# A change to a kernel

A Trainium2 kernel in raw Bass. Each change is traced through the code before it is run; then its result is given, and at the end why.

## The inputs

The reference program's inputs, by name, type and shape:

~~~text
x: float32 [8, 256, 128]
ctx_1024: float32 [8, 256, 128]
L0_attn_W_qkv: float32 [384, 128]
L0_attn_b_qkv: float32 [384]
L0_attn_W_out: float32 [128, 128]
L0_attn_b_out: float32 [128]
L0_xattn_Wq: float32 [128, 128]
L0_xattn_bq: float32 [128]
L0_xattn_Wk: float32 [128, 128]
L0_xattn_bk: float32 [128]
L0_xattn_Wv: float32 [128, 128]
L0_xattn_bv: float32 [128]
L0_ffn_scores: float32 [512, 8]
L0_ffn_expert_weights: float32 [512, 2]
L0_ffn_top_experts: int32 [512, 2]
L0_ffn_w1: float32 [128, 1024]
L0_ffn_w2: float32 [1024, 128]
L1_attn_W_qkv: float32 [384, 128]
L1_attn_b_qkv: float32 [384]
L1_xattn_Wq: float32 [128, 128]
L1_xattn_bq: float32 [128]
L1_xattn_Wk: float32 [128, 128]
L1_xattn_bk: float32 [128]
L1_xattn_Wv: float32 [128, 128]
L1_xattn_bv: float32 [128]
L1_xattn_Wo: float32 [128, 128]
L1_xattn_bo: float32 [128]
L1_ffn_routing_token: float32 [128]
L1_ffn_gamma_l: float32 [128]
L1_ffn_w1_l: float32 [64, 128]
L1_ffn_b1_l: float32 [64]
L1_ffn_w2_l: float32 [128, 64]
L1_ffn_b2_l: float32 [128]
L1_ffn_gamma_h: float32 [128]
L1_ffn_w1_h: float32 [512, 128]
L1_ffn_b1_h: float32 [512]
L1_ffn_w2_h: float32 [128, 512]
L1_ffn_b2_h: float32 [128]
~~~

## The kernel

This version passes the check below. Parts that the changes do not touch are left out, as marked.

~~~python
import concourse.bass as bass
from concourse import mybir
from contextlib import ExitStack
import numpy as np
fp32 = mybir.dt.float32
bf16 = mybir.dt.bfloat16
int32 = mybir.dt.int32
ALU = mybir.AluOpType
ACT = mybir.ActivationFunctionType
AX = mybir.AxisListType
B, S, D = 8, 256, 128
P = 128
NT = S // P
H, DH = 16, 8
HP = H // 2
ROWS = P // 2
MAXROW = ROWS - 2
UW = DH + 1
TERMS = ((0, 0), (0, 1), (0, 2), (1, 0), (1, 1), (2, 0))
STACKED = 16 * 2 * len(TERMS)
G = 4
NG = H // G
EPS = 1e-5
L = 4
FT = 4
NF = 8
NC = 5
KEFF = 144.0
TOPK = 128
JUST_BELOW = -1e-37
# ... lines 31 to 37 stand in the diff
FIRST = (0, 1, B)
AHEAD = 2
AHEAD_C = 3
SELF = (0, 2)
def build(nc, t):
    ctx = ExitStack()
    with ctx:
        def sb(name, shape, dt=fp32):
            return ctx.enter_context(nc.sbuf_tensor(name + "_sb", shape, dt))
        def ps(name, shape, dt=fp32):
            return ctx.enter_context(nc.psum_tensor(name, shape, dt))
        def sem(name):
            return ctx.enter_context(nc.semaphore(name))
        x_all = sb("x_all", [P, B * NT, D])
# ... lines 52 to 71 left out
        v_aug = sb("v_aug", [P, 4, NT, H, 32])
        negmax = sb("negmax", [P, 2, NT, H], bf16)
# ... lines 74 to 76 left out
        den_inv = sb("den_inv", [P, H, 2])
        o_tok = sb("o_tok", [P, 2, NT, D])
        oT = sb("oT", [P, 2, S])
        k_ctx = sb("k_ctx", [P, B * S])
# ... lines 81 to 88 left out
        causal = sb("causal", [P, P])
        f_stats = sb("f_stats", [P, FT, 6])
        f_mv = sb("f_mv", [P, FT, 2])
        f_rstd = sb("f_rstd", [P, FT])
        f_xn = sb("f_xn", [P, FT, D])
        f_xnT = sb("f_xnT", [P, FT * P])
        f_hT = probT[:, :, :, :].rearrange("p h t q -> p (h t q)").rearrange("p (f q) -> p f q", f=NF)
        f_w1 = sb("f_w1", [P, NF, P])
        f_w2 = sb("f_w2", [P, NF, D])
        f_ew = sb("f_ew", [P, FT, 2])
        f_wsum = sb("f_wsum", [P, FT])
        route = sb("route", [P, D])
        s_raw = sb("s_raw", [P, B, NT])
# ... lines 102 to 107 stand in the diff
        z_rstd = sb("z_rstd", [P, B, NT])
        s_junk = sb("s_junk", [P, D])
        rnorm = sb("rnorm", [P, B, NT])
        xr_scale = sb("xr_scale", [P, B, NT])
        xr = sb("xr", [P, 2, NT, D])
        xrT = sb("xrT", [P, B * S])
        d_w1 = sb("d_w1", [P, NC, P])
        d_b1 = sb("d_b1", [P, NC])
        d_w2 = sb("d_w2", [P, NC, D])
        d_b2 = sb("d_b2", [P, 2, D])
        gamma = sb("gamma", [P, 2])
        late = sb("late", [P, 8 * NC * P + 9 * S])
        stack_free = late[:, :]
        d_hT = stack_free[:, 0:8 * NC * P].rearrange("p (u f q) -> p u f q", u=2, f=NC)
        heavy = ctxT[:, :].rearrange("p (t d) -> p t d", d=D)
# ... lines 123 to 144 left out
        s1_ps = [ps(f"s1_ps{i}", [P, NT, S]) for i in range(3)]
        s2_ps = [ps(f"s2_ps{i}", [P, NT, S]) for i in range(2)]
        pv_ps = [ps("pv_ps", [P, 2, S]), s1_ps[2]]
# ... lines 148 to 150 left out
        x_in = [sem(f"x_in{i}") for i in range(4)]
        w_in, w_cross_in, w_rest_in, b_rest_in = sem("w_in"), sem("w_cross_in"), sem("w_rest_in"), sem("b_rest_in")
        ctx_in = [sem(f"ctx_in{i}") for i in range(2)]
        kv_psum, kv_copied, v_ctx_ready = sem("kv_psum"), sem("kv_copied"), sem("v_ctx_ready")
        ones_ready, stack_clear = sem("ones_ready"), sem("stack_clear")
        filled = [sem(f"filled{i}") for i in range(3)]
        v_aug_ready, pool_const = sem("v_aug_ready"), sem("pool_const")
        stats_ready, mv_ready, rstd_step, rstd_ready, xn_ready = (
            sem("stats_ready"), sem("mv_ready"), sem("rstd_step"), sem("rstd_ready"), sem("xn_ready"))
        xnT_psum, xnT_ready, qk_psum, qk_ready = sem("xnT_psum"), sem("xnT_ready"), sem("qk_psum"), sem("qk_ready")
        part1_ready, rest_ready, parts_ready = sem("part1_ready"), sem("rest_ready"), sem("parts_ready")
        v_psum, v_ready = sem("v_psum"), sem("v_ready")
        bv_ready, fold_psum, bias_folded = sem("bv_ready"), sem("fold_psum"), sem("bias_folded")
        stacked, first_keys = [sem(f"stacked{i}") for i in range(3)], sem("first_keys")
        s1_psum, max_ready, maxT_psum, maxT_ready = sem("s1_psum"), sem("max_ready"), sem("maxT_psum"), sem("maxT_ready")
        max_in = [[sem(f"max_in{i}{hf}") for hf in range(2)] for i in range(3)]
        s2_psum, exp_ready, pv_psum, uT_ready = sem("s2_psum"), sem("exp_ready"), sem("pv_psum"), sem("uT_ready")
        u_psum, inv_ready, o_ready = sem("u_psum"), sem("inv_ready"), sem("o_ready")
        oT_psum, oT_ready, y_psum = sem("oT_psum"), sem("oT_ready"), sem("y_psum")
        biased, x_ready = sem("biased"), sem("x_ready")
        causal_step = sem("causal_step")
        sc_psum, mask_step, negmax1_ready, bias_ready, prob_ready = (
            sem("sc_psum"), sem("mask_step"), sem("negmax1_ready"), sem("bias_ready"), sem("prob_ready"))
        probT_psum, probT_ready, o1_psum, inv1_ready, x_mid = (
            sem("probT_psum"), sem("probT_ready"), sem("o1_psum"), sem("inv1_ready"), sem("x_mid"))
        f_in, f_stats_ready, f_mv_ready, f_rstd_ready, f_xn_ready = (
            sem("f_in"), sem("f_stats_ready"), sem("f_mv_ready"), sem("f_rstd_ready"), sem("f_xn_ready"))
        f_xnT_psum, f_xnT_ready, f_h_psum, f_h_ready, f_y_psum, f_wsum_ready, f_x = (
            sem("f_xnT_psum"), sem("f_xnT_ready"), sem("f_h_psum"), sem("f_h_ready"), sem("f_y_psum"), sem("f_wsum_ready"), sem("f_x"))
# ... lines 180 to 185 stand in the diff
        shift_step, pick_step, score_step = sem("shift_step"), sem("pick_step"), sem("score_step")
        s_row_psum, s_row_ready, chain, shifted_ready, e_ready = (
            sem("s_row_psum"), sem("s_row_ready"), sem("chain"), sem("shifted_ready"), sem("e_ready"))
        weight_ready, w_psum, w_ready, x_final = (
            sem("weight_ready"), sem("w_psum"), sem("w_ready"), sem("x_final"))
        out_done = [sem(f"out_done{i}") for i in range(4)]
        block = ctx.enter_context(nc.Block())
        MANY = (0, B)
        def wait_stacked(eng, n):
            if n == 0:
                eng.wait_ge(first_keys, STACKED // 2)
            eng.wait_ge(stacked[n % 3], STACKED * (n // 3 + 1) - (STACKED // 2 if n % 3 == 0 else 0))
        def has(n, lo):
            return lo <= n < lo + B
# ... lines 200 to 222 left out
        def last_tiles(b):
            return tiles(3 * B + b)
# ... lines 225 to 231 left out
        def up_bank(c):
            return (s1_ps if c < NC else s2_ps)[c % 2][:, :, :].rearrange("p t q -> p (t q)")
        def heavy_bank(b):
            return s1_ps[b % 2][:, 0, :].rearrange("p (t d) -> p t d", d=D)
        def light_bank(b):
            return (prep_ps, out_ps2)[b % 2][:, 0, :].rearrange("p (t d) -> p t d", d=D)
# ... lines 238 to 252 left out
        def _(sp):
            def load_x(c):
                tiles = slice(4 * c, 4 * c + 4)
                sp.dma_start(x_all[:, tiles, :], t["x"].rearrange("b (t p) d -> p (b t) d", p=P)[:, tiles, :]).then_inc(x_in[c], 16)
            def load_b_vo(ls, landed):
                sp.dma_start(b_vo[:, ls, :, :].rearrange("p l w d -> p (l w d)"),
                             t["b_vo"][ls].rearrange("l w d -> (l w d)").partition_broadcast(P)).then_inc(landed, 16)
            load_x(0)
            sp.dma_start(w_att[:, 0:1, :, :], t["w_att"][0:1].rearrange("l w p d -> p l w d")).then_inc(w_in, 16)
            sp.dma_start(b_qkv[:, :, :], t["b_qkv"]).then_inc(w_in, 16)
            load_b_vo(slice(0, 1), w_in)
            sp.dma_start(w_att[:, 1:2, :, :], t["w_att"][1:2].rearrange("l w p d -> p l w d")).then_inc(w_cross_in, 16)
            def fill_stack(s3):
                sp.wait_ge(stack_clear, s3 + 1)
                sp.dma_start(max_rows(s3, 1), one_rows[:, :].unsqueeze(1).broadcast_to([2, HP, S])).then_inc(filled[s3], 16)
            load_x(1)
            sp.wait_ge(ones_ready, 1)
# ... lines 270 to 272 left out
            def load_for_later(i):
                if i in (-2, -1):
                    load_x(i + 4)
                if i == 0:
                    sp.dma_start(w_att[:, 2:L, :, :], t["w_att"][2:L].rearrange("l w p d -> p l w d")).then_inc(w_rest_in, 16)
                if i == 3:
                    sp.dma_start(f_w1[:, :, :], t["f_w1"]).then_inc(f_in, 16)
                    sp.dma_start(f_ew[:, :, :], t["f_ew"]).then_inc(f_in, 16)
                if i == 4:
                    sp.dma_start(f_w2[:, :, :], t["f_w2"]).then_inc(f_in, 16)
                if i == 5:
                    for dst, name in ((d_w1[:, :, :], "d_w1"), (d_b1[:, :], "d_b1"), (gamma[:, :], "gamma")):
                        sp.dma_start(dst, t[name]).then_inc(d_in, 16)
                if i == 6:
                    sp.dma_start(d_w2[:, :, :], t["d_w2"]).then_inc(d_in, 16)
                    sp.dma_start(d_b2[:, :, :].rearrange("p l d -> p (l d)"), t["d_b2"].rearrange("l d -> (l d)").partition_broadcast(P)).then_inc(d_in, 16)
                    sp.dma_start(route[:, :], t["route"].partition_broadcast(P)).then_inc(d_in, 16)
            def load_stack(n):
                u, s3 = n % 2, n % 3
                sp.wait_ge(parts_ready, n + 1)
                if n >= 3:
                    sp.wait_ge(s2_psum, H * (n - 2))
                for r, (jq, jk) in enumerate(TERMS):
                    for a, j in ((0, jq),) if n == 0 else ((0, jq), (1, jk)):
                        sp.dma_start(stack[r::DH, s3, a], parts[:, u, a, j, :]).then_inc(stacked[s3], 16)
            for lo in MANY:
                for i in range(lo - 3, lo + B):
                    if has(i + 3, lo):
# ... lines 301 to 306 stand in the diff
                sp.dma_start(t["out"].rearrange("b (t p) d -> p (b t) d", p=P)[:, two, :], x_all[:, two, :]).then_inc(out_done[c], 16)
            for c in range(4):
                sp.wait_ge(out_done[c], 16)
        @block.gpsimd
        def _(pool):
            pool.memset(ident[:, :], 0.0).then_inc(pool_const, 1)
            pool.memset(minus_half[:, :], -0.5).then_inc(pool_const, 1)
            pool.wait_ge(pool_const, 2)
            pool.affine_select(out=ident[:, :], in_=ident[:, :], compare_op=ALU.not_equal, fill=1.0, base=0,
                               pattern=[[-1, P]], channel_multiplier=1).then_inc(pool_const, 1)
            pool.wait_ge(pool_const, 3)
            pool.tensor_copy(ident_bf[:, :], ident[:, :]).then_inc(pool_const, 1)
# ... lines 319 to 331 left out
            def add_bias(m):
# ... lines 333 to 336 left out
                x2 = x_all[:, tiles(n), :]
# ... lines 338 to 347 left out
            def mask_of_ranks():
                pool.memset(rank_mask[:, :, :], 0.0).then_inc(mask_ready, 1)
                pool.wait_ge(mask_ready, 1)
                for k in range(NT):
                    pool.affine_select(out=rank_mask[:, k, :], in_=rank_mask[:, k, :], compare_op=ALU.is_ge, fill=JUST_BELOW,
                                       base=-k * P, pattern=[[1, S]], channel_multiplier=-1).then_inc(mask_ready, 1)
                    pool.wait_ge(mask_ready, 2 * k + 2)
                    pool.affine_select(out=rank_mask[:, k, :], in_=rank_mask[:, k, :], compare_op=ALU.not_equal, fill=NEVER_ABOVE,
                                       base=-k * P, pattern=[[1, S]], channel_multiplier=-1).then_inc(mask_ready, 1)
            def z_norms(b):
# ... lines 358 to 364 left out
                pool.tensor_tensor(s_tok[:, b, :], s_raw[:, b, :], rs, ALU.mult).then_inc(s_tok_ready, 1)
# ... lines 366 to 374 left out
            def light_bias_(b):
                if b == 0:
                    pool.wait_ge(d_in, 96)
                pool.wait_ge(xr_ready, b + 1)
                x2 = x_all[:, last_tiles(b), :]
                pool.tensor_tensor(x2, x2, d_b2[:, 1:2, :].broadcast_to([P, NT, D]), ALU.add).then_inc(light_bias, 1)
            def xr_last():
                b = B - 1
                pool.wait_ge(rn_ready, B)
                pool.wait_ge(xrT_psum, b - 1)
                for k in range(NT):
                    i = pool.tensor_scalar(xr[:, b % 2, k, :], x_all[:, last_tiles(b).start + k, :], z_mv[:, b, k, 0:1], xr_scale[:, b, k:k + 1],
                                           ALU.subtract, ALU.mult)
                i.then_inc(xr_ready, 1)
            def f_rstd_step():
                pool.wait_ge(f_mv_ready, FT)
                pool.tensor_scalar(f_rstd[:, :], f_mv[:, :, 1], EPS, None, ALU.add).then_inc(f_rstd_ready, 1)
                pool.wait_ge(f_rstd_ready, 1)
# ... lines 393 to 399 stand in the diff
                            f_rstd_step()
                for n in range(lo, lo + B):
                    if n == 0:
                        rstd_step_(0)
                        rstd_step_(1)
                        clear_stack(1)
                        clear_stack(2)
                        load_first_keys()
                    elif 2 <= n < B or n >= B + AHEAD_C:
                        rstd_step_(item(n))
# ... lines 410 to 429 stand in the diff
                pool.tensor_tensor(h2, h2, d_b2[:, 0:1, :].broadcast_to([P, NT, D]), ALU.add).then_inc(heavy_ready, 1)
        @block.scalar
        def _(act):
            def exps(n, h):
                c = H * n + h
                act.wait_ge(s2_psum, c + 1)
                if c >= 8:
                    act.wait_ge(pv_psum, c // G - 1)
                act.activation(probT[:, c % 8], s2_ps[c % 2][:, :, :], ACT.Exp, scale=DH ** -0.5).then_inc(exp_ready, 1)
            def xnT_copy(n):
                bank = pv_ps[0] if in_middle(n) else prep_ps
                act.wait_ge(xnT_psum, n + 1)
# ... lines 442 to 446 left out
                act.activation(xnT[:, n % 2, :], bank[:, 0, :], ACT.Copy).then_inc(xnT_ready, 1)
# ... lines 448 to 459 left out
            def kv_copy(b):
                act.wait_ge(kv_psum, b + 1)
                act.activation(k_ctx[:, S * b:S * b + S], s2_ps[b % 2][:, 0, :], ACT.Identity,
                               bias=b_qkv[:, 1, 1:2]).then_inc(kv_copied, 1)
                act.activation(v_ctx[:, b].rearrange("p t d -> p (t d)"), s2_ps[b % 2][:, 1, :], ACT.Copy).then_inc(kv_copied, 1)
            def max_copy(n, hf):
# ... lines 466 to 468 left out
                act.activation(maxrow[:, n % 2, hf, :], prep_bf[0:DH, 0, 0:S], ACT.Copy).then_inc(maxT_ready, 1)
            def place_max(n, hf):
                u, s3 = n % 2, n % 3
                act.wait_ge(maxT_ready, 2 * n + hf + 1)
                act.dma_start(max_rows(s3, 0)[:, HP // 2 * hf:HP // 2 * (hf + 1), :], maxrow[:, u, hf, :]).then_inc(max_in[s3][hf], 16)
            def u_copy(n):
# ... lines 475 to 477 left out
                act.activation(uT[:, n % 2], pv_ps[0][:, :, :], ACT.Copy).then_inc(uT_ready, 1)
            def v_copy(m):
# ... lines 480 to 485 left out
                act.activation(v_aug[:, m % 4, :, :, 0:DH].rearrange("p t h d -> p (t h) d"),
                               prep_ps[:, 0, :].rearrange("p (h d) -> p h d", d=DH), ACT.Copy).then_inc(v_ready, 1)
# ... lines 488 to 492 left out
            def xrT_copy(b):
                act.wait_ge(xrT_psum, b + 1)
                act.activation(xrT[:, S * b:S * b + S], prep_ps[:, 0, :], ACT.Copy).then_inc(xrT_ready, 1)
            def hidden(q, f):
                c = NC * q + f
                act.wait_ge(d_h_psum, c + 1)
                if q >= 2:
                    act.wait_ge(d_y_psum, 4 * (q - 1))
                act.activation(d_hT[:, q % 2, f, :], up_bank(c), ACT.Gelu, bias=d_b1[:, f:f + 1]).then_inc(d_h_ready, 1)
            def oT_copy(n):
# ... lines 503 to 505 left out
                act.activation(oT[:, n % 2, :], out_ps[:, 0:S], ACT.Copy).then_inc(oT_ready, 1)
            def softmax_exps(n):
# ... lines 508 to 511 left out
                for k in range(NT):
                    w = P if n >= 2 * B and k == 0 else S
                    act.activation(prob[:, r % 2, k, 0:w], s1_ps[r % 2][:, k, 0:w], ACT.Exp, bias=negbias[:, r % 2, k:k + 1],
                                   scale=D ** -0.5, accum_out=den[:, r % 2, k:k + 1]).then_inc(prob_ready, 1)
            def probT_copy(n):
# ... lines 517 to 521 left out
                act.activation(probT1[:, r % 2, 0:w], s2_ps[r % 2][:, :, :].rearrange("p t q -> p (t q)")[:, 0:w],
                               ACT.Copy).then_inc(probT_ready, 1)
            def f_xnT_copy():
                act.wait_ge(f_xnT_psum, 1)
                act.activation(f_xnT[:, :], prep_ps[:, :, :].rearrange("p t q -> p (t q)"), ACT.Copy).then_inc(f_xnT_ready, 1)
# ... lines 527 to 537 left out
            for lo in MANY:
# ... lines 539 to 566 left out
                for i in steps_of(lo):
                    x = prepared(i, lo)
                    for h in range(H):
                        if has(i, lo):
                            exps(i, h)
                        if h == 1 and has(i - 1, lo):
                            u_copy(i - 1)
                        if h == 3 and has(i, lo):
                            max_copy(i, 1)
                        if h == 4 and has(i, lo):
                            place_max(i, 1)
                        if h == 3 and x is not None:
                            xnT_copy(x)
                        for _ in range(KV_AT.get(i, ()).count(h)):
                            kv_copy(kv_done)
                            kv_done += 1
                        if h == 7 and x is not None:
                            qk_copy(x)
                        if (i, h) == (-3, 7):
                            value_biases()
                        if h == 11 and has(i + 1, lo):
                            max_copy(i + 1, 0)
                        if h == 12 and has(i + 1, lo):
                            place_max(i + 1, 0)
                        if h == 11 and has(i - 1, lo):
# ... lines 592 to 629 stand in the diff
            def prepare_v_aug(slots, count):
                dve.memset(v_aug[:, slots].rearrange("p s t h d -> p (s t h d)"), 0.0).then_inc(v_aug_ready, 1)
                dve.wait_ge(v_aug_ready, count + 1)
                dve.memset(v_aug[:, slots, :, :, DH:DH + 1].rearrange("p s t h d -> p (s t h) d"), 1.0).then_inc(v_aug_ready, 1)
            prepare_v_aug(slice(0, 2), 0)
            def ln_stats(n):
                u, l = n % 2, n // B
                if l == 0 and n % 2 == 0:
                    dve.wait_ge(x_in[n // 2], 16)
                if l == 1:
                    dve.wait_ge(x_ready, n - B + 1)
                if l == 2:
                    dve.wait_ge(x_mid, batch(n) + 1)
# ... lines 643 to 646 left out
                for k in range(NT):
                    dve.bn_stats(stats[:, u, k, :], x_all[:, tiles(n).start + k, :]).then_inc(stats_ready, 1)
# ... lines 649 to 651 left out
            def ln_apply(n):
# ... lines 653 to 656 left out
                for k in range(NT):
                    i = dve.tensor_scalar(xn[:, u, k, :], x_all[:, tiles(n).start + k, :], mv[:, u, k, 0:1], rstd[:, u, k:k + 1],
# ... lines 659 to 672 left out
            def row_max(n, h):
                c = H * n + h
# ... lines 675 to 677 left out
                dve.tensor_reduce(negmax[:, n % 2, :, max_column(max_head(h))], s1_ps[c % 3][:, :, :], axis=AX.X, op=ALU.max,
                                  negate=True).then_inc(max_ready, 1)
            def normalise(n):
# ... lines 681 to 687 left out
                dve.tensor_tensor(o_tok[:, u].rearrange("p t (j s d) -> p (t j) s d", s=2, d=DH),
                                  strips[:, :, 0:2 * UW].rearrange("p j (s e) -> p j s e", e=UW)[:, :, :, 0:DH],
                                  den_inv[:, :, :].unsqueeze(3).broadcast_to([P, H, 2, DH]), ALU.mult).then_inc(o_ready, 1)
            def residual(n):
                dve.wait_ge(y_psum, n + 1)
                dve.wait_ge(biased, n + 1)
                x2 = x_all[:, tiles(item(n)), :]
# ... lines 695 to 703 left out
            def softmax_bias(n):
                r = n - B
                sc = s1_ps[r % 2]
# ... lines 707 to 724 left out
            def residual_one(n):
# ... lines 726 to 730 left out
                for k in range(NT):
                    i = dve.scalar_tensor_tensor(out=x_all[:, first + k, :], in0=out_ps[:, k * D:(k + 1) * D],
                                                 scalar=den_inv1[:, r % 2, k:k + 1], in1=x_all[:, first + k, :],
                                                 op0=ALU.mult, op1=ALU.add)
                i.then_inc(x_mid, 1)
            def f_norm_stats():
                dve.wait_ge(x_mid, FT // NT)
                for k in range(FT):
                    dve.bn_stats(f_stats[:, k, :], x_all[:, k, :]).then_inc(f_stats_ready, 1)
# ... lines 740 to 742 left out
            def f_apply():
                dve.wait_ge(f_rstd_ready, 2)
                for k in range(FT):
                    dve.tensor_scalar(f_xn[:, k, :], x_all[:, k, :], f_mv[:, k, 0:1], f_rstd[:, k:k + 1],
# ... lines 747 to 749 left out
            def f_residual(k):
# ... lines 751 to 753 left out
                dve.scalar_tensor_tensor(out=x_all[:, k, :], in0=out_ps[:, S:S + D], scalar=f_wsum[:, k:k + 1],
                                         in1=x_all[:, k, :], op0=ALU.mult, op1=ALU.add).then_inc(f_x, 1)
            def z_norm_stats(b):
                dve.wait_ge(x_ready, B + b + 1)
                for k in range(NT):
                    dve.bn_stats(z_stats[:, b % 2, k, :], x_all[:, last_tiles(b).start + k, :]).then_inc(z_stats_ready, 1)
# ... lines 760 to 762 left out
            def z_route(b):
# ... lines 764 to 766 left out
                for k in range(NT):
                    c = NT * b + k
                    if c >= 1:
                        dve.wait_ge(s_raw_ready, c)
                    dve.scalar_tensor_tensor(out=s_junk[:, :], in0=x_all[:, last_tiles(b).start + k, :], scalar=z_mv[:, b, k, 0:1], in1=route[:, :],
                                             op0=ALU.subtract, op1=ALU.mult, accum_out=s_raw[:, b, k:k + 1]).then_inc(s_raw_ready, 1)
            def xr_apply(b):
                dve.wait_ge(rn_ready, b + 1)
                if b >= 2:
                    dve.wait_ge(xrT_psum, b - 1)
                for k in range(NT):
                    i = dve.tensor_scalar(xr[:, b % 2, k, :], x_all[:, last_tiles(b).start + k, :], z_mv[:, b, k, 0:1], xr_scale[:, b, k:k + 1],
                                          ALU.subtract, ALU.mult)
                i.then_inc(xr_ready, 1)
# ... lines 781 to 792 stand in the diff
                dve.tensor_scalar(d_w1[:, 0:NC - 1, :], d_w1[:, 0:NC - 1, :], gamma[:, 0:1], D ** 0.5, ALU.mult, ALU.mult).then_inc(d_folded, 1)
                dve.tensor_scalar(d_w1[:, NC - 1, :], d_w1[:, NC - 1, :], gamma[:, 1:2], D ** 0.5, ALU.mult, ALU.mult).then_inc(d_folded, 1)
                dve.memset(ones[:, :], 1.0).then_inc(s_row_ready, 1)
                dve.memset(k_inv[:, :], 1.0 / KEFF).then_inc(s_row_ready, 1)
                dve.memset(level[:, 0:1], S / KEFF * float(np.exp(LEVEL0))).then_inc(chain, 1)
            for lo in MANY:
                if lo == B:
                    fold_gamma()
                    for i in range(B, 3 * B + 1):
                        if i == B:
                            normalise(B - 1)
                        if B <= i < 3 * B:
# ... lines 805 to 826 left out
                for i in steps_of(lo):
                    x = prepared(i, lo)
                    for h in range(H):
# ... lines 830 to 834 left out
                        if has(i + 1, lo):
# ... lines 836 to 842 left out
                        if h == 4 and has(i - 1, lo):
                            normalise(i - 1)
                        if (i, h) == (-3, 9):
                            split(dve, 0)
                            fold_bias(0)
                        if (i, h) == (-2, 9):
                            split(dve, 1)
                        if (i, h) == (B - 1, 9) and lo == 0:
                            fold_bias(1)
                        if h == 15 and has(i - 1, lo):
                            residual(i - 1)
                        if lo == B and has(i - 2, lo):
                            if h == 3:
# ... lines 856 to 869 stand in the diff
            z_route(B - 1)
            ranks(B - 2)
            dve.wait_ge(s_row_psum, 1)
            dve.tensor_copy(s_row[:, :], pv_ps[0][0:B, 0, :]).then_inc(s_row_ready, 1)
            dve.wait_ge(s_row_ready, 3)
            dve.tensor_reduce(shift[:, :], s_row[:, :], axis=AX.X, op=ALU.max).then_inc(s_row_ready, 1)
            dve.wait_ge(s_row_ready, 4)
            dve.tensor_scalar(shift[:, :], shift[:, :], 0.0, -LEVEL0, ALU.min, ALU.add).then_inc(s_row_ready, 1)
            dve.wait_ge(s_row_ready, 5)
            def reshift():
                dve.tensor_scalar(shifted[:, :], s_row[:, :], shift[:, 0:1], TOP, ALU.subtract, ALU.min).then_inc(shifted_ready, 1)
            reshift()
            ranks(B - 1)
# ... lines 883 to 907 left out
            dve.tensor_scalar(highest[:, :], s1_ps[2][0:B, 1, :], TOPK - 0.5, None, ALU.is_lt).then_inc(pick_step, 1)
# ... lines 909 to 935 left out
            for b in range(B):
                for k in range(NT):
                    c = NT * b + k
                    if k == 0:
                        dve.wait_ge(heavy_ready, b + 1)
                        dve.wait_ge(light_done, b + 1)
                    x1 = x_all[:, last_tiles(b).start + k, :]
                    dve.scalar_tensor_tensor(out=x1, in0=heavy[:, c, :], scalar=w_tok[:, k, b:b + 1], in1=x1,
                                             op0=ALU.mult, op1=ALU.add).then_inc(x_final, 1)
        @block.tensor
        def _(pe):
# ... lines 947 to 989 left out
            def max_transpose(n, hf):
                pe.wait_ge(max_ready, H * n + 8 * hf + 8)
# ... lines 992 to 994 left out
            def scores(n, h, k):
                c, s3 = H * n + h, n % 3
# ... lines 997 to 1001 left out
            def scores_for_max(n, h, k):
                c, s3 = H * n + h, n % 3
                p, hp = max_head(h) % 2, h // 2
                rows = slice(ROWS * p, ROWS * p + MAXROW)
                i = pe.matmul(s1_ps[c % 3][:, k, :], stack[rows, s3, 0, hp, k * P:(k + 1) * P], stack[rows, s3, 1, hp, :],
# ... lines 1007 to 1009 left out
            def both_scores(n, h, second, first):
                c, d = H * n + h, H * (n + 1) + h
# ... lines 1012 to 1016 left out
                if first:
# ... lines 1018 to 1021 left out
                    if d >= 3:
                        pe.wait_ge(max_ready, d - 2)
# ... lines 1024 to 1028 left out
            def weighted_sum(n, g):
                pe.wait_ge(exp_ready, H * n + G * (g + 1))
# ... lines 1031 to 1053 left out
                for k in range(NT):
                    i = pe.transpose(out_ps[:, k * P:(k + 1) * P], o_tok[:, n % 2, k, :], ident[:, :])
                i.then_inc(oT_psum, 1)
            def xr_transpose(b):
                pe.wait_ge(xr_ready, b + 1)
                for k in range(NT):
                    i = pe.transpose(prep_ps[:, 0, k * P:(k + 1) * P], xr[:, b % 2, k, :], ident[:, :])
                i.then_inc(xrT_psum, 1)
            def out_project(n):
                pe.wait_ge(oT_ready, n + 1)
                for k in range(NT):
                    i = pe.matmul(out_ps[:, k * D:(k + 1) * D], oT[:, n % 2, k * P:(k + 1) * P], w_att[:, item(n) // B, 3, :],
                                  start=True, stop=True)
# ... lines 1067 to 1075 stand in the diff
                i.then_inc(others_psum, 1)
            def rank_transpose():
                pe.wait_ge(rank_ready, NT * B)
                for k in range(NT):
                    i = pe.transpose(s1_ps[2][0:B, 1, k * P:(k + 1) * P], rank[:, k, :], ident[:, :])
                i.then_inc(rank_psum, 1)
            def up(q, chunks=range(NC)):
                for f in chunks:
                    c = NC * q + f
                    if c >= 2:
                        pe.wait_ge(d_h_ready, c - 1)
                    pe.matmul(up_bank(c), d_w1[:, f, :], xrT[:, 2 * S * q:2 * S * (q + 1)],
                              start=True, stop=True).then_inc(d_h_psum, 1)
            def scores_one(n):
# ... lines 1090 to 1093 left out
                for k in range(NT):
                    w = P if n >= 2 * B and k == 0 else S
                    keys = k_ctx[:, S * batch(n):S * batch(n) + S] if n < 2 * B else qkf[:, u, 1, 0:w]
                    i = pe.matmul(s1_ps[r % 2][:, k, 0:w], qkf[:, u, 0, k * P:(k + 1) * P], keys, start=True, stop=True)
# ... lines 1098 to 1149 left out
            for lo in MANY:
                if lo == B:
                    for i in range(B, 3 * B + 1):
                        if i == B:
                            weighted_sum(B - 1, 3)
                            pe.wait_ge(max_ready, H * B)
# ... lines 1156 to 1178 left out
                        if i == B:
                            pe.wait_ge(exp_ready, H * B)
# ... lines 1181 to 1200 left out
                prep_free = (qk_ready, 2 * (3 * B + AHEAD_C)) if lo else None
                kv_done = 0 if lo == 0 else B
                for i in steps_of(lo):
                    x = prepared(i, lo)
                    if i == B:
                        pe.wait_ge(probT_ready, 2 * B)
                        pe.wait_ge(xnT_ready, 3 * B + AHEAD_C)
                        pe.wait_ge(v_ready, v_count(3 * B + AHEAD_C - 1))
                        pe.wait_ge(x_mid, 2 * B)
                    if x == B:
                        pe.wait_ge(w_rest_in, 16)
                    for h in range(H):
# ... lines 1213 to 1220 stand in the diff
                            if prep_free:
                                pe.wait_ge(*prep_free)
                            max_transpose(i, 1)
                            prep_free = (maxT_ready, 2 * i + 2)
                        if h == 3 and has(i - 1, lo):
                            u_transpose(i - 1)
                        if h == 4 and x is not None:
                            if prep_free:
                                pe.wait_ge(*prep_free)
                            xn_transpose(x)
                            prep_free = (xnT_ready, x + 1)
                        if h % G == 1 and h >= G and has(i, lo):
                            weighted_sum(i, h // G - 1)
                        if h == 7 and x is not None:
                            qk_project(x)
                            prep_free = (qk_ready, 2 * (x + 1))
                        if (i, h) == (-3, 7):
                            fold_matmul(0)
                        if (i, h) == (B - 1, 7) and lo == 0:
                            pe.wait_ge(*prep_free)
                            fold_matmul(1)
                            prep_free = (bias_folded, 2)
                        if h == 11 and has(i - 1, lo):
                            o_transpose(i - 1)
                        if h == 10 and has(i + 1, lo):
                            if prep_free:
                                pe.wait_ge(*prep_free)
                            max_transpose(i + 1, 0)
                            prep_free = (maxT_ready, 2 * (i + 1) + 1)
                        for _ in range(KV_AT.get(i, ()).count(h)):
                            kv_project(kv_done)
                            kv_done += 1
                        if h == 14 and x is not None and x // B != 1:
                            if prep_free:
                                pe.wait_ge(*prep_free)
                            v_project(x)
# ... lines 1257 to 1267 stand in the diff
                    i = pe.transpose(pv_ps[1][:, 0, k * B:(k + 1) * B], weight[:, k * P:(k + 1) * P], ident[0:B, 0:B])
                i.then_inc(w_psum, 1)
            def down(q):
                for e in range(2):
                    b = 2 * q + e
                    pe.wait_ge(d_h_ready, NC * (q + 1))
                    if b >= 2:
                        pe.wait_ge(light_done, b - 1)
                        pe.wait_ge(heavy_copied, b - 1)
                    toks = [slice((NT * e + k) * P, (NT * e + k + 1) * P) for k in range(NT)]
                    for k in range(NT):
                        for f in range(NC - 1):
                            i = pe.matmul(heavy_bank(b)[:, k, :], d_hT[:, q % 2, f, toks[k]], d_w2[:, f, :],
                                          start=(f == 0), stop=(f == NC - 2))
                    i.then_inc(d_y_psum, 1)
                    pe.wait_ge(light_bias, b + 1)
                    for k in range(NT):
                        pe.matmul(light_bank(b)[:, k, :], ident[:, :], x_all[:, last_tiles(b).start + k, :], start=True, stop=False)
                        i = pe.matmul(light_bank(b)[:, k, :], d_hT[:, q % 2, NC - 1, toks[k]], d_w2[:, NC - 1, :],
                                      start=False, stop=True)
                    i.then_inc(d_y_psum, 1)
            def s_rows():
                pe.wait_ge(s_tok_ready, B)
                pe.wait_ge(uT_ready, 2 * B)
                for k in range(NT):
                    i = pe.transpose(pv_ps[0][0:B, 0, k * P:(k + 1) * P], s_tok[:, :, k], ident[:, :])
# ... lines 1294 to 1317 stand in the diff
            rank_transpose()
            pe.wait_ge(light_done, 1)
            xr_transpose(B - 1)
            up(2)
            down(1)
            pe.wait_ge(xrT_ready, B)
            up(3)
            down(2)
            down(3)
            weight_transpose()
def laid_out(i):
    def pad(a, axis):
# ... lines 1330 to 1350 left out
    out["f_w2"] = i["L0_ffn_w2"].reshape(NF, P, D).transpose(1, 0, 2)
    out["f_ew"] = i["L0_ffn_expert_weights"].reshape(FT, P, 2).transpose(1, 0, 2)
    out["d_w1"] = np.concatenate([i["L1_ffn_w1_h"].T, pad(i["L1_ffn_w1_l"].T, 1)], 1).reshape(D, NC, P)
    out["d_w2"] = np.concatenate([i["L1_ffn_w2_h"].T, pad(i["L1_ffn_w2_l"].T, 0)], 0).reshape(NC, P, D).transpose(1, 0, 2)
    out["d_b1"] = np.concatenate([i["L1_ffn_b1_h"], pad(i["L1_ffn_b1_l"], 0)]).reshape(NC, P).T
    out["d_b2"] = np.stack([i["L1_ffn_b2_h"], i["L1_ffn_b2_l"]])
    out["gamma"] = np.stack([i["L1_ffn_gamma_h"], i["L1_ffn_gamma_l"]], -1)
    out["route"] = i["L1_ffn_routing_token"]
    return {k: np.ascontiguousarray(v) for k, v in out.items()}
def kernel(**inputs):
    import concourse.bacc as bacc
    from concourse.bass_utils import run_bass_kernel_spmd
# ... lines 1363 to 1368 stand in the diff
    return r.results[0]["out"]
~~~

## The check

Each version is built for the chip and then run in the instruction-level simulator with its race detector on. The run must end, and the outputs must be finite and agree with the reference within bounds. A version can fail by a data race, a semaphore race, a deadlock, NaN or inf, wrong values, a read of memory that it has not written, or a refusal by the build. The simulator fills memory that was never written with NaN and refuses most reads of bytes that still belong to an earlier tile.

## Change 1, to the kernel above

~~~diff
--- before.py
+++ after.py
@@ -31,7 +31,7 @@
 NEVER_ABOVE = 3e38
 BLOCKS = (25, 24)
 LEVEL0 = 62.0
-RANKED = 5
+SPREAD = 6
 TOP = 80.0
 LN2 = float(np.log(2.0))
 KV_AT = {-2: (15, 15, 15), -1: (1, 4, 7, 10, 13)}
@@ -102,6 +102,7 @@
         s_tok = sb("s_tok", [P, B, NT])
         rank_mask = sb("rank_mask", [P, NT, S])
         rank_junk = sb("rank_junk", [P, S])
+        others = k_ctx[:, :].rearrange("p (b q) -> p b q", q=S)
         rank = sb("rank", [P, NT, B])
         z_stats = sb("z_stats", [P, 2, NT, 6])
         z_mv = sb("z_mv", [P, B, NT, 2])
@@ -180,6 +181,7 @@
         d_in, d_folded, s_tok_ready, z_stats_ready, z_mv_ready, s_raw_ready, rn_step, rn_ready = (
             sem("d_in"), sem("d_folded"), sem("s_tok_ready"), sem("z_stats_ready"), sem("z_mv_ready"), sem("s_raw_ready"), sem("rn_step"), sem("rn_ready"))
         mask_ready, others_psum, rank_ready, rank_psum = sem("mask_ready"), sem("others_psum"), sem("rank_ready"), sem("rank_psum")
+        s_kept, others_in = sem("s_kept"), sem("others_in")
         xr_ready, xrT_psum, xrT_ready, light_bias = sem("xr_ready"), sem("xrT_psum"), sem("xrT_ready"), sem("light_bias")
         d_h_psum, d_h_ready, d_y_psum, light_done, heavy_copied, heavy_ready = (
             sem("d_h_psum"), sem("d_h_ready"), sem("d_y_psum"), sem("light_done"), sem("heavy_copied"), sem("heavy_ready"))
@@ -301,6 +303,11 @@
                         load_stack(i + 3)
                     if lo == 0:
                         load_for_later(i)
+            for b in range(SPREAD):
+                sp.wait_ge(s_tok_ready, b + 1)
+                sp.dma_start(t["s_kept"][b].rearrange("(p k) -> p k", k=NT), s_tok[:, b, :]).then_inc(s_kept, 16)
+                sp.wait_ge(s_kept, 16 * (b + 1))
+                sp.dma_start(others[:, b, :], t["s_kept"][b].partition_broadcast(P)).then_inc(others_in, 16)
             for c in range(4):
                 sp.wait_ge(x_final, 4 * c + 4)
                 two = slice(last_tiles(2 * c).start, last_tiles(2 * c + 1).stop)
@@ -393,7 +400,6 @@
                 pool.tensor_tensor(f_rstd[:, :], f_rstd[:, :], minus_half[:, :], ALU.pow).then_inc(f_rstd_ready, 1)
             for lo in MANY:
                 if lo == B:
-                    mask_of_ranks()
                     for n in range(B, 3 * B + AHEAD_C):
                         rstd_step_(n)
                         if n == B + 6:
@@ -410,20 +416,22 @@
                     add_bias(n)
                     if lo == B and n >= lo + 5:
                         z_norms(n - lo - 5)
-                    if lo == B and n >= lo + 6:
-                        light_bias_(n - lo - 6)
+                    if lo == B and n >= lo + 7:
+                        light_bias_(n - lo - 7)
                     if n not in FIRST:
                         split(pool, n)
+                    if n == B - 1:
+                        mask_of_ranks()
                     if lo == 0 and B // 2 > n - 3 >= 0:
                         v_ctx_bias(2 * (n - 3))
                         v_ctx_bias(2 * (n - 3) + 1)
             for b in range(3, B):
                 z_norms(b)
                 if b < B - 1:
-                    light_bias_(b - 1)
+                    light_bias_(b - 2)
             xr_last()
-            light_bias_(B - 2)
-            light_bias_(B - 1)
+            for b in range(B - 3, B):
+                light_bias_(b)
             for b in range(B):
                 pool.wait_ge(heavy_copied, b + 1)
                 h2 = heavy[:, NT * b:NT * b + NT, :]
@@ -592,38 +600,39 @@
                             oT_copy(i - 1)
                         if h == 15 and x is not None and has(i + 3, lo):
                             v_copy(i + 3)
-                        if h == 0 and lo == B and has(i - 3, lo):
+                        if h == 13 and lo == B and has(i - 3, lo):
                             xrT_copy(i - 3 - B)
             def shift_exp(j):
                 act.wait_ge(shifted_ready, j + 1)
                 act.activation(e_row[:, :], shifted[:, :], ACT.Exp).then_inc(e_ready, 1)
-            def branch_copies(q):
-                for b in (2 * q, 2 * q + 1):
-                    act.wait_ge(d_y_psum, 2 * b + 1)
-                    act.activation(heavy[:, NT * b:NT * b + NT, :], heavy_bank(b), ACT.Copy).then_inc(heavy_copied, 1)
-                    act.wait_ge(d_y_psum, 2 * b + 2)
-                    act.activation(x_all[:, last_tiles(b), :], light_bank(b), ACT.Copy).then_inc(light_done, 1)
+            def branch_copies(b):
+                act.wait_ge(d_y_psum, 2 * b + 1)
+                act.activation(heavy[:, NT * b:NT * b + NT, :], heavy_bank(b), ACT.Copy).then_inc(heavy_copied, 1)
+                act.wait_ge(d_y_psum, 2 * b + 2)
+                act.activation(x_all[:, last_tiles(b), :], light_bank(b), ACT.Copy).then_inc(light_done, 1)
             def hiddens(q, chunks):
                 for f in chunks:
                     hidden(q, f)
+            xrT_copy(B - 3)
             u_copy(2 * B - 1)
             act.wait_ge(d_in, 96)
             hiddens(0, (0, 1))
             oT_copy(2 * B - 1)
-            xrT_copy(B - 3)
-            hiddens(0, (2, 3))
+            hiddens(0, (2,))
             xrT_copy(B - 2)
-            hiddens(0, (4,))
+            hiddens(0, (3, 4))
             hiddens(1, range(NC))
             shift_exp(0)
             branch_copies(0)
+            branch_copies(1)
             xrT_copy(B - 1)
             hiddens(2, range(NC))
-            branch_copies(1)
+            branch_copies(2)
             shift_exp(1)
+            branch_copies(3)
             hiddens(3, range(NC))
-            branch_copies(2)
-            branch_copies(3)
+            for b in range(4, B):
+                branch_copies(b)
         @block.vector
         def _(dve):
             dve.memset(one_rows[:, :], 1.0).then_inc(ones_ready, 1)
@@ -781,12 +790,18 @@
             def ranks(b):
                 if b == 0:
                     dve.wait_ge(mask_ready, 2 * NT + 1)
-                dve.wait_ge(others_psum, b + 1)
+                if b < SPREAD:
+                    dve.wait_ge(others_in, 16 * (b + 1))
+                    above = others[:, b, :].rearrange("p (i t) -> p t i", t=NT)
+                else:
+                    dve.wait_ge(others_psum, b + 1 - SPREAD)
+                    above = s1_ps[2][:, 0, :].rearrange("p (t i) -> p t i", t=NT)
                 for k in range(NT):
                     c = NT * b + k
                     if c >= 1:
                         dve.wait_ge(rank_ready, c)
-                    dve.scalar_tensor_tensor(out=rank_junk[:, :], in0=s1_ps[2][:, 0, :], scalar=s_tok[:, b, k:k + 1], in1=rank_mask[:, k, :],
+                    dve.scalar_tensor_tensor(out=rank_junk[:, :].rearrange("p (t i) -> p t i", t=NT), in0=above, scalar=s_tok[:, b, k:k + 1],
+                                             in1=rank_mask[:, k, :].rearrange("p (t i) -> p t i", t=NT),
                                              op0=ALU.subtract, op1=ALU.is_gt, accum_out=rank[:, k, b:b + 1]).then_inc(rank_ready, 1)
             def fold_gamma():
                 dve.wait_ge(d_in, 96)
@@ -856,14 +871,15 @@
                                 z_norm_stats(i - 2 - B)
                             if h == 7:
                                 z_route(i - 2 - B)
-                            if h == 12:
-                                xr_apply(i - 2 - B)
+                        if lo == B and has(i - 3, lo) and h == 2:
+                            xr_apply(i - 3 - B)
                         if i == 2 * B - 1 and h % 3 == 2:
                             ranks(h // 3)
             z_norm_stats(B - 2)
+            xr_apply(B - 3)
             z_route(B - 2)
             normalise(2 * B - 1)
-            ranks(RANKED)
+            ranks(SPREAD - 1)
             xr_apply(B - 2)
             residual(2 * B - 1)
             z_norm_stats(B - 1)
@@ -1067,9 +1083,7 @@
                 i.then_inc(y_psum, 1)
             def spread_scores(b):
                 pe.wait_ge(s_tok_ready, b + 1)
-                if b == 0:
-                    pe.wait_ge(max_ready, 2 * H * B)
-                if b >= 1:
+                if b > SPREAD:
                     pe.wait_ge(rank_ready, NT * b)
                 for k in range(NT):
                     i = pe.transpose(s1_ps[2][:, 0, k * P:(k + 1) * P], s_tok[:, b, k:k + 1].broadcast_to([P, P]), ident[:, :])
@@ -1213,8 +1227,6 @@
                         if (i, h) == (0, 0):
                             pe.wait_ge(kv_copied, 2 * B)
                         both_scores(i, h, has(i, lo), has(i + 1, lo))
-                        if i == 2 * B - 1 and h % 3 == 2:
-                            spread_scores(h // 3)
                         if h == 1 and has(i - 1, lo):
                             weighted_sum(i - 1, 3)
                         if h == 3 and has(i, lo):
@@ -1257,11 +1269,11 @@
                             prep_free = (v_ready, v_count(x))
                         if h == 15 and has(i - 1, lo):
                             out_project(i - 1)
-                        if h == 15 and lo == B and has(i - 2, lo) and i - 2 < lo + B - 1:
+                        if h == 13 and lo == B and has(i - 3, lo):
                             if prep_free:
                                 pe.wait_ge(*prep_free)
-                            xr_transpose(i - 2 - B)
-                            prep_free = (xrT_ready, i - 2 - B + 1)
+                            xr_transpose(i - 3 - B)
+                            prep_free = (xrT_ready, i - 3 - B + 1)
             def weight_transpose():
                 pe.wait_ge(weight_ready, 1)
                 for k in range(NT):
@@ -1294,24 +1306,25 @@
                 i.then_inc(s_row_psum, 1)
             pe.wait_ge(d_folded, 2)
             pe.wait_ge(xrT_ready, 2)
-            up(0, (0, 1))
+            pe.wait_ge(max_ready, 2 * H * B)
             weighted_sum(2 * B - 1, 3)
-            spread_scores(RANKED)
+            up(0, (0,))
             u_transpose(2 * B - 1)
+            up(0, (1,))
             o_transpose(2 * B - 1)
-            pe.wait_ge(maxT_ready, 4 * B)
-            up(0, (2, 3))
+            pe.wait_ge(xrT_ready, B - 3)
+            xr_transpose(B - 3)
+            up(0, (2,))
             out_project(2 * B - 1)
             spread_scores(B - 2)
             pe.wait_ge(xrT_ready, B - 2)
             xr_transpose(B - 2)
-            up(0, (4,))
-            pe.wait_ge(xrT_ready, 4)
+            up(0, (3, 4))
             pe.wait_ge(exp_ready, 2 * H * B)
-            up(1, (0, 1, 2))
+            up(1, (0,))
             s_rows()
             spread_scores(B - 1)
-            up(1, (3, 4))
+            up(1, (1, 2, 3, 4))
             pe.wait_ge(xrT_ready, B - 1)
             pe.wait_ge(x_ready, 2 * B)
             down(0)
@@ -1363,6 +1376,7 @@
     arrays = laid_out({k: np.asarray(v) for k, v in inputs.items()})
     nc = bacc.Bacc("TRN2", target_bir_lowering=False, num_devices=1)
     dram = {k: nc.dram_tensor(k, a.shape, mybir.dt.from_np(a.dtype), kind="ExternalInput").ap() for k, a in arrays.items()}
+    dram["s_kept"] = nc.dram_tensor("s_kept", (SPREAD, S), fp32).ap()
     dram["out"] = nc.dram_tensor("out", (B, S, D), fp32, kind="ExternalOutput").ap()
     build(nc, dram)
     r = run_bass_kernel_spmd(nc, [arrays], core_ids=[0])
~~~

### Trace

1. The diff, hunk by hunk.
- `RANKED` goes and `SPREAD = 6` comes.
- `others` views `k_ctx` as [P, 8, 256].
- Semaphores `s_kept` and `others_in` are added.
- SP gains six store and broadcast-load pairs through DRAM `s_kept`.
- Pool: `mask_of_ranks` moves to `n == B - 1`, and `light_bias_` lags one batch more.
- ACT: the in-loop `xrT_copy` moves to h == 13 with i-3. `branch_copies` is taken per batch. `xrT_copy(B - 3)` now stands before `u_copy(2 * B - 1)`.
- DVE: `ranks` reads `others` for b < 6 and `s1_ps[2]` for 6 and 7. `xr_apply` moves to i-3, h == 2, with `xr_apply(B - 3)` after the loop.
- PE: `spread_scores` remains for b = 6 and 7 only. `xr_transpose` moves to i-3, h == 13. The tail is reordered.
- `kernel` adds the DRAM tensor `s_kept`, (6, 256).

2. Shapes of the new operands. `s_kept[b]` holds 256 values, stored as "(p k)" with k = 2, so token (p, k) sits at 2p+k. The broadcast row is read as "p (i t) -> p t i", which gives t = k and i = p. The mask is viewed "(t i)" with column t*128+i. These agree. A DRAM source may repeat for a broadcast, and the s_tok column is [128, 2] on both sides. The shapes close.

3. Does `others` overwrite keys still in use? `scores_one` reads `k_ctx` for n < 2B in the middle stage. The load for b = 0 follows `s_tok_ready` 1, from `z_norms(0)`, which comes through `z_route(0)` and `z_norm_stats(0)` with `x_ready` at 9. Item 8 of that last layer follows the middle stage through `x_mid`, so the keys have been read. This closes on the visible chain.

4. Store and reload through DRAM. SP waits `s_kept` at 16, 32, ..., 96 before each load, and the next store is issued only after that wait, so a single store is in flight at a time. The reload is ordered after the store.

5. `others_in`. Load b adds 16. DVE waits `16 * (b + 1)`: 16, 32, 48, 64, 80 in the loop and 96 after it. Is load b+1 issued only after load b has landed? Between them SP waits `s_tok_ready` b+2 and `s_kept` 16*(b+2), and neither depends on `others_in`. Loads 0 and 1 can therefore be in flight on one semaphore, and `wait 16` can be met by parts of both. The Trainium skill (DMA: Bandwidth & Descriptors) warns that two DMAs sharing one semaphore can satisfy a wait early, and that completion is not FIFO per issuing engine. This is an open semaphore race. By the time `ranks(0)` runs at i = 15 the first loads have probably landed, so its bite depends on schedule and on the detector's model.

6. Rank bank on PE. `spread_scores(6)` no longer waits on ranks. `s1_ps[2]` was last read by `row_max`, and `pe.wait_ge(max_ready, 2 * H * B)` now heads the tail. b = 7 waits `rank_ready` 14, which is after ranks(6). `others_psum` counts 1 and 2 against waits b+1-6 = 1 and 2. The counts hold.

7. Pool order. `mask_of_ranks` raises `mask_ready` to 5 in the first stage, and DVE waits 2*2+1 = 5. `light_bias_(0)` falls at n = 15; then the loop over b = 3..6 gives z_norms(3), light 1, up to z_norms(6), light 4, then z_norms(7). After `xr_last` come light 5, 6, 7. Every batch appears once. `light_bias_(2)` waits `xr_ready` 3, from `xr_apply(2)` at i = 13. No hold-up appears in the printed waits.

8. Which batches do the in-loop `xr_transpose` and `xrT_copy` cover? Both need `has(i - 3, lo)` with lo = 8. SP's matching loop ends at i = 15, and the separate tail calls for item 15 (`u_copy`, `weighted_sum(2 * B - 1, 3)`) show that these loops end there too. So i = 11..15 gives b = 0..4. Batch 5 (`B - 3`) is left to the tails on both engines.

9. The ACT tail begins:
`xrT_copy(B - 3)`
`u_copy(2 * B - 1)`
The first does `act.wait_ge(xrT_psum, b + 1)`, that is 6. In-loop transposes bring `xrT_psum` to 5. The sixth increment comes only from PE's tail call `xr_transpose(B - 3)`.

10. The PE tail reads: `weighted_sum(2 * B - 1, 3)`, `up(0, (0,))`, `u_transpose(2 * B - 1)`, `up(0, (1,))`, `o_transpose(2 * B - 1)`, `pe.wait_ge(xrT_ready, B - 3)`, `xr_transpose(B - 3)`. The transpose stands behind `u_transpose(15)` and `o_transpose(15)`.

11. Can `u_transpose(15)` go before `u_copy(15)`? Its body is left out. `u_copy` is the printed writer of `uT`, with `.then_inc(uT_ready, 1)`, and the value chain is pv_psum, uT_ready, u_psum, inv_ready, o_ready, oT_psum by the semaphores' names and order. `normalise(15)` produces `o_tok`, which `o_transpose(15)` reads, and it depends on the transposed u. So PE must wait for `uT_ready` of item 15, which ACT raises only after `xrT_copy(5)`.

12. The cycle: ACT waits for `xrT_psum` 6; PE raises it only after `u_transpose(15)`; PE needs `uT_ready` 16; ACT raises that after the ACT wait. Is there another producer? `xr_last` and `xr_apply` raise only `xr_ready`. Could ACT go past the blocked wait? The Trainium skill (PSUM) states that ScalarE's queue is strict FIFO, and one engine's instruction stream holds both calls. In the removed lines the ACT copy of B-3 stood after `oT_copy(2 * B - 1)`, and PE's transpose of B-3 was inside the loop. Both sides moved in opposite directions. Nothing printed breaks the cycle.

13. The rest of the ACT tail. `hiddens(0, (2,))` follows `oT_copy(15)`, and `up(0, (2,))` waits for `d_h_ready` 1, given by `hiddens(0, (0, 1))`. That order would be consistent were the earlier cycle not there. `branch_copies` keeps the order of batches 0..7.

14. Weighing. Two faults stand. The `others_in` race depends on two loads being in flight together and on how DMAs of one queue are modelled; if the detector reports it, it would be earlier in the run. The ACT and PE cycle is met on every schedule and stops the run in the last item's tail. The hidden body of `u_transpose` could only spare it by reading `uT` unordered. The forecast is a deadlock, with a semaphore race as the alternative.

Verdict before the run: it deadlocks (chance of passing: 3 in 100).

### Result

The version deadlocked.

~~~text
DeadlockException: Deadlock detected!
simulate(): machine quiescent with 8 timeline(s) still parked — deadlock:
  Core 0: PE waits for ACT, ACT waits for PE.
  Core 0: PE is stuck at I-7228 (EventSemaphore, just before kernel.py:1066): uT_ready (Sem154) is 15 and must be >= 16. ACT I-2288 (Activation, kernel.py:486) would add 1, but comes 2 instructions after I-2285, where ACT is stuck.
  Core 0: ACT is stuck at I-2285 (Activation, kernel.py:503): xrT_psum (Sem201) is 5 and must be >= 6. PE I-7240 (Matmult, kernel.py:1076) would add 1, but comes 10 instructions after I-7228, where PE is stuck; 2 more instructions would add to it.
  Core 0: DVE is stuck at I-3818 (EventSemaphore, just before kernel.py:695): u_psum (Sem155) is 15 and must be >= 16. PE I-7232 (Matmult, kernel.py:1066) would add 1, but comes 4 instructions after I-7228, where PE is stuck.
  Core 0: SP is stuck at I-318 (DMACopy, kernel.py:314): x_final (Sem221) is 0 and must be >= 4. DVE I-4001 (TensorScalarPtr, kernel.py:959) would add 1, but comes 99 instructions after I-3818, where DVE is stuck; 15 more instructions would add to it.
  Core 0: PL is stuck at I-822 (TensorScalarPtr, kernel.py:367): z_mv_ready (Sem190) is 14 and must be >= 16. DVE I-3838 (BNStatsAggregate, kernel.py:771) would add 1, but comes 13 instructions after I-3818, where DVE is stuck; 1 more instruction would add to it.
~~~

## Trying a fix

Step 12 found the deadlock: PE lacks `uT_ready` 16, ACT lacks `xrT_psum` 6. `xrT_copy(B - 3)` must follow `oT_copy(2 * B - 1)`, matching PE's order. Step 5's unordered `others_in` increments, not in the message, are closed with an SP wait.

~~~diff
--- before.py
+++ after.py
@@ -309,4 +309,5 @@
                 sp.wait_ge(s_kept, 16 * (b + 1))
                 sp.dma_start(others[:, b, :], t["s_kept"][b].partition_broadcast(P)).then_inc(others_in, 16)
+                sp.wait_ge(others_in, 16 * (b + 1))
             for c in range(4):
                 sp.wait_ge(x_final, 4 * c + 4)
@@ -614,9 +615,9 @@
                 for f in chunks:
                     hidden(q, f)
-            xrT_copy(B - 3)
             u_copy(2 * B - 1)
             act.wait_ge(d_in, 96)
             hiddens(0, (0, 1))
             oT_copy(2 * B - 1)
+            xrT_copy(B - 3)
             hiddens(0, (2,))
             xrT_copy(B - 2)
~~~

ACT now takes u, hidden chunks 0 and 1, oT, then batch 5, as PE supplies them. `xr_transpose(B - 2)` still waits for `xrT_ready` 6, so `prep_ps` stays protected. SP's new wait depends only on its own load. The tail beyond this point has not yet run: a hidden order between `ranks`, `s_rows` and the branch copies, or a race in a left-out body, is the remaining risk. A pass is likelier than not. Chance of passing: 80 in 100.

The patched version passed the check.

The pass confirms the moved copy, the only edit on the PE and ACT cycle; the patched version was not run on a chip. "Step 5's unordered `others_in` increments" is false: the store between two loads, with its wait for `s_kept`, already orders them by the DMA rule given below. "Must follow `oT_copy(2 * B - 1)`" is stricter than the cycle needs: by the message and the printed lines, the copy has only to follow `u_copy(2 * B - 1)`, which raises the `uT_ready` that PE lacks (the waits of `o_transpose` are left out, and that order was not run). The added SP wait is therefore more order than needed, was not tested alone, and gives up the overlap of load b with the next store.

## Why change 1 failed

The rule that decides the case is that ScalarE does not pass its own blocked wait: its queue is strict FIFO by the PSUM page of the Trainium skill, and the message shows ACT held there. Before the change the loop made the transpose of batch 5, and its ACT copy came after `oT_copy(2 * B - 1)`.

A chip should hang as well: it has the same waits, and the page has MATMULs start and complete in program order too (not run).

The trace in hindsight. Steps 9 to 12 decided it, and they hold. Step 5 goes too far, and with it the two faults of step 14. Before load b+1 SP waits for `s_kept` at 16*(b+2), from a store issued after load b. By the DMA page that step 5 names, each engine's increment lands only after every earlier write of that engine. If that store runs on all 16 engines, as its 128 partitions give by the page's rule, load b has landed by then and the two loads do not overlap. An increment ordered after those that a `wait_ge` counts is safe. The patched version adds a wait there, so its pass says nothing on whether the check would have objected without it. Step 11 rested on the left-out body of `u_transpose`; the message settles it with `uT_ready` 15 of 16. Step 8 rested on the left-out `steps_of`; `xrT_psum` at 5 settles that too.

To carry over. When a producer moves later on one engine, or its consumer moves earlier on another, list both streams side by side and check that no wait needs an increment that sits behind work the waiting engine has still to do.
